# A change to a kernel

A Trainium2 kernel in Tile. Each change is traced through the code before it is run; then its result is given, and at the end why.

## The inputs

The reference program's inputs, by name, type and shape:

~~~text
L0_attn_hidden_states: float32 [2, 512, 512]
L0_attn_Wq: float32 [512, 4096]
L0_attn_bq: float32 [4096]
L0_attn_Wk: float32 [512, 4096]
L0_attn_bk: float32 [4096]
L0_attn_Wv: float32 [512, 4096]
L0_attn_bv: float32 [4096]
L0_attn_Wo: float32 [4096, 512]
L0_attn_bo: float32 [512]
L0_attn_gq: float32 [4096]
L0_attn_gk: float32 [4096]
L0_ffn_W_base: float32 [512, 512]
L0_ffn_b_base: float32 [512]
L0_ffn_W_gate: float32 [8, 512]
L0_ffn_W_thr: float32 [1, 512]
L0_ffn_b_thr: float32 [1]
L0_ffn_A: float32 [8, 16, 512]
L0_ffn_B: float32 [8, 512, 16]
~~~

## The kernel

This version passes the check below.

~~~python
from contextlib import ExitStack
import concourse.bass as bass
import concourse.tile as tile
from concourse import mybir
from concourse.bass import ts
from concourse.bass_isa import ReduceOp
from concourse.masks import make_identity
from concourse._compat import with_exitstack
F32 = mybir.dt.float32
AF = mybir.ActivationFunctionType
ALU = mybir.AluOpType
AX = mybir.AxisListType
P = 128
S = 512
D = 512
H = 32
INNER = H * P
NT = S // P
NK = D // P
GH = 4
E, R = 8, 16
ET = mybir.EngineType
IN_ORDER = {ET.PE, ET.DVE, ET.Activation, ET.Pool}
LN_EPS = 1e-5
RMS_EPS = 1e-6
@with_exitstack
def kernel_body(ctx: ExitStack, tc: tile.TileContext, x, wq, wk, wv, wo, vecs, rows, wbase, gates, bexp, out):
    nc = tc.nc
    B = x.shape[0]
    N = H * B
    const = ctx.enter_context(tc.tile_pool(name="const", bufs=1))
    xpool = ctx.enter_context(tc.tile_pool(name="xpool", bufs=B * NT))
    npool = ctx.enter_context(tc.tile_pool(name="npool", bufs=B * NK))
    vpool = ctx.enter_context(tc.tile_pool(name="vpool", bufs=2 * B * NT))
    qpool = ctx.enter_context(tc.tile_pool(name="qpool", bufs=5))
    kpool = ctx.enter_context(tc.tile_pool(name="kpool", bufs=5))
    opool = ctx.enter_context(tc.tile_pool(name="opool", bufs=GH * B + 10))
    spool = ctx.enter_context(tc.tile_pool(name="spool", bufs=3))
    tmp = ctx.enter_context(tc.tile_pool(name="tmp", bufs=6))
    wpool = ctx.enter_context(tc.tile_pool(name="wpool", bufs=4))
    small = ctx.enter_context(tc.tile_pool(name="small", bufs=4))
    psum = ctx.enter_context(tc.tile_pool(name="psum", bufs=4, space=bass.MemoryType.PSUM))
    dram = ctx.enter_context(tc.tile_pool(name="dram", bufs=1, space=bass.MemoryType.DRAM))
    def tt(name):
        return tmp.tile([P, 512], F32, tag="tmp", name=name)
    def wide(name):
        return spool.tile([P, NT, 512], F32, tag="wide", name=name)
    turn_of = [0]
    def pt(name, tag=None):
        if tag is None:
            tag = ("ps", "aux")[turn_of[0] % 2]
            turn_of[0] += 1
        return psum.tile([P, 512], F32, tag=tag, name=name)
    def load_x(b, t, name):
        xt = xpool.tile([P, D], F32, tag="x", name=f"{name}{b}_{t}")
        nc.sync.dma_start(out=xt, in_=x[b, ts(t, P), :])
        return xt
    def load_w(src, name):
        w = wpool.tile([P, 4, 512], F32, tag="w", name=name)
        nc.sync.dma_start(out=w, in_=src.rearrange("(c p) f -> p c f", p=P))
        return w
    xs = [[load_x(b, t, "x") for t in range(NT)] for b in range(B)]
    wq0 = load_w(wq[:, ts(0, GH * P)], "w_q0")
    ident = const.tile([P, P], F32, tag="ident", name="ident")
    make_identity(nc, ident)
    ones = const.tile([P, P], F32, tag="ones", name="ones")
    nc.gpsimd.memset(ones, 1.0)
    epst = const.tile([P, 3], F32, tag="epst", name="epst")
    nc.gpsimd.memset(epst[:, 0:1], LN_EPS)
    nc.gpsimd.memset(epst[:, 1:2], RMS_EPS)
    nc.gpsimd.memset(epst[:, 2:3], P * RMS_EPS)
    vec = const.tile([P, 5, H], F32, tag="vec", name="vec")
    nc.sync.dma_start(out=vec, in_=vecs)
    bq, bk, bv = (vec[:, i, :] for i in range(3))
    row = const.tile([P, 2 * D + 1], F32, tag="row", name="row")
    nc.sync.dma_start(out=row, in_=rows.partition_broadcast(P))
    bo_b, bbase_b, bthr = row[:, 0:D], row[:, D : 2 * D], row[:, 2 * D : 2 * D + 1]
    nbthr = const.tile([P, 1], F32, tag="nbthr", name="nbthr")
    gate_sb = const.tile([P, NK, E * R + E + 1], F32, tag="gate", name="gate_sb")
    nc.sync.dma_start(out=gate_sb, in_=gates.rearrange("(c p) f -> p c f", p=P))
    bexp_sb = const.tile([P, D], F32, tag="bexp", name="bexp_sb")
    nc.sync.dma_start(out=bexp_sb, in_=bexp)
    def norms(srcs, name):
        waiting = []
        def ready():
            i, mv, rs = waiting.pop(0)
            nc.vector.reciprocal(rs, rs)
            shift = small.tile([P, 1], F32, tag="shift", name=f"shift_{name}_{i}")
            nc.vector.scalar_tensor_tensor(shift, mv[:, 0:1], -1.0, rs, ALU.mult, ALU.mult)
            return i, rs, shift
        for i, src in enumerate(srcs):
            st = small.tile([P, 6], F32, tag="st", name=f"st_{name}_{i}")
            mv = small.tile([P, 2], F32, tag="mv", name=f"mv_{name}_{i}")
            nc.vector.bn_stats(st, src)
            nc.vector.bn_aggr(mv, st)
            rs = small.tile([P, 1], F32, tag="rs", name=f"rs_{name}_{i}")
            nc.scalar.activation(rs, mv[:, 1:2], AF.Sqrt, bias=epst[:, 0:1], scale=1.0)
            waiting.append((i, mv, rs))
            if i > 0:
                yield ready()
        yield ready()
    def norm_transposed(tiles, name, tag):
        n = wide(f"n_{name}")
        pss = [pt(f"nt_{name}_{c}", tag) for c in range(NK)]
        for i, rs, shift in norms(tiles, name):
            nc.scalar.activation(n[:, i, :], tiles[i], AF.Identity, bias=shift, scale=rs)
            for c in range(NK):
                nc.tensor.transpose(pss[c][:, ts(i, P)], n[:, i, ts(c, P)], ident)
        outs = []
        for c in range(NK):
            o = npool.tile([P, 512], F32, tag="nT", name=f"nT_{name}_{c}")
            if c % 2 == 0:
                nc.vector.tensor_copy(o, pss[c])
            else:
                nc.scalar.copy(o, pss[c])
            outs.append(o)
        return outs
    def project(xTs, w_src, bias, name, pool, keep, accs, first=None):
        for g in range(H // GH):
            w = first if g == 0 and first is not None else load_w(w_src[:, ts(g, GH * P)], f"w_{name}{g}")
            turns = [(j, b) for j in range(GH) for b in range(B)]
            if first is not None and g == 0:
                turns.sort(key=lambda turn: turn[1])
            for j, b in turns:
                h = g * GH + j
                if b == len(xTs):
                    xTs.append(norm_transposed(xs[b], f"a{b}", "aux"))
                ps = pt(f"ps_{name}{b}_{h}")
                for c in range(NK):
                    nc.tensor.matmul(ps, w[:, c, ts(j, P)], xTs[b][c], start=(c == 0), stop=(c == NK - 1))
                o = pool.tile([P, 512], F32, tag=name, name=f"{name}{b}_{h}")
                nc.vector.tensor_scalar(o, ps, bias[:, h : h + 1], None, ALU.add)
                nc.sync.dma_start(out=keep[b, h], in_=o)
                if h == 0:
                    nc.scalar.activation(accs[b], o, AF.Square)
                else:
                    sq = tt(f"sq_{name}{b}_{h}")
                    nc.scalar.activation(sq, o, AF.Square)
                    nc.gpsimd.tensor_tensor(accs[b], accs[b], sq, ALU.add)
                yield h, b
    def attention():
        xTs = [norm_transposed(xs[0], "a0", "aux")]
        nc.vector.tensor_scalar(nbthr, bthr, -1.0, None, ALU.mult)
        gqk = const.tile([P, H], F32, tag="gqk", name="gqk")
        nc.vector.tensor_tensor(gqk, vec[:, 3, :], vec[:, 4, :], ALU.mult)
        same = const.tile([P, 4, 32], F32, tag="same", name="same")
        for i in range(4):
            rows32 = slice(32 * i, 32 * i + 32)
            for j in range(4):
                nc.vector.tensor_copy(same[rows32, j, :], ident[rows32, rows32])
        rqs = [const.tile([P, 512], F32, tag=f"rq{b}", name=f"rq{b}") for b in range(B)]
        rks = [const.tile([P, NT], F32, tag=f"rk{b}", name=f"rk{b}") for b in range(B)]
        keptq = dram.tile([B, H, P, 512], F32, tag="q", name="keptq")
        keptk = dram.tile([B, H, P, 512], F32, tag="k", name="keptk")
        accq = [xpool.tile([P, 512], F32, tag="x", name=f"accq{b}") for b in range(B)]
        acck = [xpool.tile([P, 512], F32, tag="x", name=f"acck{b}") for b in range(B)]
        for _ in project(xTs, wq, bq, "q", qpool, keptq, accq, wq0):
            pass
        for turn in project(xTs, wk, bk, "k", kpool, keptk, acck):
            if turn == (1, 0):
                for b in range(B):
                    ssq = pt(f"ssq{b}")
                    nc.tensor.matmul(ssq, ones, accq[b], start=True, stop=True)
                    nc.scalar.activation(rqs[b], ssq, AF.Sqrt, bias=epst[:, 1:2], scale=1.0 / INNER)
                    nc.vector.reciprocal(rqs[b], rqs[b])
        def key_scales(b):
            ssk = pt(f"ssk{b}")
            for t in range(NT):
                nc.tensor.matmul(ssk[:, t : t + 1], acck[b][:, ts(t, P)], ones[:, 0:1], start=True, stop=True)
            nc.scalar.activation(rks[b], ssk[:, 0:NT], AF.Sqrt, bias=epst[:, 2:3], scale=float(P) / INNER)
            nc.vector.reciprocal(rks[b], rks[b])
        vs, wvs, wos = {}, {}, {}
        def load_wv(g):
            if g < H // GH:
                wvs[g] = load_w(wv[:, ts(g, GH * P)], f"wv{g}")
        def load_wo(g):
            wos[g] = load_w(wo[ts(g, GH * P), :], f"wo{g}")
        def values(g, n):
            b, t = divmod(n, NT)
            ps = pt(f"psv{b}_{g}_{t}")
            for c in range(NK):
                nc.tensor.matmul(ps, xTs[b][c][:, ts(t, P)], wvs[g][:, c, :], start=(c == 0), stop=(c == NK - 1))
            v = vpool.tile([P, 512], F32, tag="v", name=f"v{b}_{g}_{t}")
            nc.scalar.copy(v, ps)
            vs[b, g, t] = v
        qs, kk = {}, {}
        def fetch(i):
            h, b = divmod(i, B)
            k = kpool.tile([P, 512], F32, tag="k", name=f"kh{b}_{h}")
            nc.sync.dma_start(out=k, in_=keptk[b, h])
            q = qpool.tile([P, 512], F32, tag="q", name=f"qh{b}_{h}")
            nc.sync.dma_start(out=q, in_=keptq[b, h])
            qs[i], kk[i] = q, k
        def scaled(i):
            h, b = divmod(i, B)
            nc.vector.scalar_tensor_tensor(qs[i], qs[i], gqk[:, h : h + 1], rqs[b], ALU.mult, ALU.mult)
        ss, ms = {}, {}
        def scores(i):
            h, b = divmod(i, B)
            s = wide(f"s{b}_{h}")
            for k in range(NT):
                ps = pt(f"pss{b}_{h}_{k}")
                nc.tensor.matmul(ps, kk[i][:, ts(k, P)], qs[i], start=True, stop=True)
                nc.scalar.activation(s[:, k, :], ps, AF.Copy, scale=rks[b][:, k : k + 1])
            m = tt(f"m{b}_{h}")
            nc.vector.tensor_tensor(m, s[:, 0, :], s[:, 1, :], ALU.max)
            nc.vector.tensor_tensor(m, m, s[:, 2, :], ALU.max)
            nc.vector.tensor_tensor(m, m, s[:, 3, :], ALU.max)
            top = tt(f"top{b}_{h}")
            nc.gpsimd.partition_all_reduce(top, m, P, ReduceOp.max)
            ss[i], ms[i] = s, top
        def sums(i):
            s = ss[i]
            d = tt(f"d{i}")
            nc.vector.tensor_tensor(d, s[:, 0, :], s[:, 1, :], ALU.add)
            nc.vector.tensor_tensor(d, d, s[:, 2, :], ALU.add)
            nc.vector.tensor_tensor(d, d, s[:, 3, :], ALU.add)
            return d
        def turned(i, d):
            dT = tt(f"dT{i}")
            nc.vector.transpose(dT, d)
            part = small.tile([P, 16], F32, tag="part", name=f"part{i}")
            nc.vector.tensor_reduce(part, dT.rearrange("p (j r) -> p j r", r=32), AX.X, ALU.add)
            return part
        def reciprocals(i, part):
            psd = pt(f"psd{i}")
            nc.tensor.matmul(psd[:, 0:16], same.rearrange("p i c -> p (i c)"), part, start=True, stop=True)
            inv = small.tile([P, 16], F32, tag="inv", name=f"inv{i}")
            nc.vector.reciprocal(inv, psd[:, 0:16])
            r = tt(f"r{i}")
            nc.vector.transpose(
                r.rearrange("p (j c) -> p j c", c=32), inv.unsqueeze(2).to_broadcast([P, 16, 32])
            )
            return r
        def exponentials(i):
            s, top = ss[i], ms[i]
            nc.vector.tensor_tensor(s, s, top.unsqueeze(1).to_broadcast([P, NT, 512]), ALU.subtract)
            nc.scalar.activation(s, s, AF.Exp)
        os = {}
        def weighted(i):
            h, b = divmod(i, B)
            g, j = divmod(h, GH)
            po = pt(f"o{b}_{h}")
            for k in range(NT):
                nc.tensor.matmul(po, vs[b, g, k][:, ts(j, P)], ss[i][:, k, :], start=(k == 0), stop=(k == NT - 1))
            return po
        def divided(i, po, r):
            h, b = divmod(i, B)
            o = opool.tile([P, 512], F32, tag="o", name=f"oh{b}_{h}")
            nc.vector.tensor_tensor(o, po, r, ALU.mult)
            nc.scalar.activation(o, o, AF.Identity, bias=bv[:, h : h + 1], scale=1.0)
            os[b, h] = o
        ys = [xpool.tile([P, 512], F32, tag="x", name=f"y{n}") for n in range(B * NT)]
        def outward(g, n, tag=None):
            b, t = divmod(n, NT)
            ps = pt(f"psy{b}_{g}_{t}", tag)
            for j in range(GH):
                o = os[b, g * GH + j]
                nc.tensor.matmul(ps, o[:, ts(t, P)], wos[g][:, j, :], start=(j == 0), stop=(j == GH - 1))
            return lambda: nc.vector.tensor_tensor(ys[n], ps, bo_b if g == 0 else ys[n], ALU.add)
        G = GH * B
        NG = H // GH
        v_tasks = {i: [] for i in range(N)}
        for k in range(NT):
            v_tasks[k // 2].append((0, NT + k))
        for k in range(G):
            v_tasks[2 + k * 6 // G].append((1, k))
        for i in range(G, N - G):
            v_tasks[i].append((i // G + 1, i % G))
        o_tasks = {i: [] for i in range(N)}
        early = G * (NG - 2) * 7 // 8
        for k in range(G * (NG - 1)):
            i = G + k * 8 // 7 if k < early else N - G + (k - early) * G // (G * (NG - 1) - early)
            o_tasks[i].append((k // G, k % G))
        load_wv(0)
        load_wv(1)
        for i in range(3):
            fetch(i)
        for i in range(2):
            scaled(i)
        for n in range(NT):
            if n >= 2:
                key_scales(n - 2)
            values(0, n)
        scores(0)
        exponentials(0)
        for i in range(N):
            g, n = divmod(i, G)
            if i + 3 < N:
                fetch(i + 3)
            if i + 2 < N:
                scaled(i + 2)
            if n == 4:
                load_wo(g)
                load_wv(g + 2)
            d = sums(i)
            if i + 1 < N:
                scores(i + 1)
            adds = [outward(*task) for task in o_tasks[i]]
            for task in v_tasks[i]:
                values(*task)
            part = turned(i, d)
            if i + 1 < N:
                exponentials(i + 1)
            for add in adds:
                add()
            po = weighted(i)
            divided(i, po, reciprocals(i, part))
        again = [[kpool.tile([P, 512], F32, tag="k", name=f"xr{b}_{t}") for t in range(NT)] for b in range(B)]
        for b in range(B):
            for t in range(NT):
                nc.sync.dma_start(out=again[b][t], in_=x[b, ts(t, P), :])
        wb = load_w(wbase, "wb")
        adds = [outward(NG - 1, n, "ps") for n in range(NT)]
        for add in adds:
            add()
        adds = [outward(NG - 1, NT + n, "aux") for n in range(NT)]
        for b in range(B):
            x2 = ys[b * NT : (b + 1) * NT]
            for _ in residual(again[b], x2, f"r{b}"):
                pass
            if b == 0:
                first = ffn(0, x2, wb)
                next(first)
                for add in adds:
                    add()
                next(first)
            else:
                second = ffn(1, x2, wb)
                for part in (second, first, first, second, second):
                    next(part)
                for _ in first:
                    pass
                for _ in second:
                    pass
    def residual(xts, ys, name):
        waiting = []
        def add():
            i, rs = waiting.pop(0)
            nc.vector.scalar_tensor_tensor(ys[i], ys[i], rs, xts[i], ALU.mult, ALU.add)
            return i
        for i, rs, shift in norms(ys, name):
            nc.scalar.activation(xts[i], xts[i], AF.Identity, bias=shift, scale=1.0)
            if waiting:
                yield add()
            waiting.append((i, rs))
        yield add()
    def ffn(b, xs, w):
        xT = norm_transposed(xs, f"f{b}", "ps" if b == 0 else "aux")
        yield
        hs = tmp.tile([P, NT, E * R + E + 1], F32, tag="hs", name=f"hs{b}", bufs=1)
        for t in range(NT):
            ps = pt(f"hg{b}_{t}", "aux")
            for c in range(NK):
                nc.tensor.matmul(
                    ps[:, 0 : E * R + E + 1], xT[c][:, ts(t, P)], gate_sb[:, c, :], start=(c == 0), stop=(c == NK - 1)
                )
            nc.scalar.copy(hs[:, t, :], ps[:, 0 : E * R + E + 1])
        pss = []
        for t in range(NT):
            ps = pt(f"f{b}_{t}", "ps")
            for c in range(NK):
                nc.tensor.matmul(ps, xT[c][:, ts(t, P)], w[:, c, :], start=(c == 0), stop=False)
            pss.append(ps)
        yield
        def sm(name, n=NT):
            return small.tile([P, n], F32, tag=name, name=f"{name}{b}", bufs=1)
        def per_token(v):
            return v.unsqueeze(2).to_broadcast([P, NT, E])
        gl = hs[:, :, E * R : E * R + E]
        mx = sm("gmx")
        nc.vector.tensor_reduce(mx, gl, AX.X, ALU.max)
        ew = small.tile([P, NT, E], F32, tag="ew", name=f"ew{b}", bufs=1)
        nc.vector.tensor_tensor(ew, gl, per_token(mx), ALU.subtract)
        nc.scalar.activation(ew, ew, AF.Exp)
        thr = sm("thr")
        nc.scalar.activation(thr, hs[:, :, E * R + E], AF.Exp, bias=nbthr, scale=-1.0)
        nc.vector.tensor_scalar(thr, thr, 8.0, 8.0, ALU.mult, ALU.add)
        nc.vector.reciprocal(thr, thr)
        se = sm("gse")
        nc.vector.tensor_reduce(se, ew, AX.X, ALU.add)
        nc.vector.reciprocal(se, se)
        nc.vector.tensor_tensor(ew, ew, per_token(se), ALU.mult)
        nc.vector.tensor_tensor(ew, ew, per_token(thr), ALU.subtract)
        nc.vector.tensor_scalar(ew, ew, 0.0, None, ALU.max)
        ws = sm("gws")
        nc.vector.tensor_reduce(ws, ew, AX.X, ALU.add)
        iz = sm("giz")
        nc.vector.tensor_scalar(iz, ws, 0.0, None, ALU.is_equal)
        nc.vector.tensor_tensor(ws, ws, iz, ALU.add)
        nc.vector.reciprocal(ws, ws)
        nc.vector.tensor_scalar(ws, ws, 2.0, None, ALU.mult)
        nc.vector.tensor_tensor(ew, ew, per_token(ws), ALU.mult)
        pst = pt(f"hT{b}", "aux")
        for t in range(NT):
            hw = tt(f"hw{b}_{t}")
            nc.vector.tensor_tensor(
                hw[:, 0 : E * R].rearrange("p (e r) -> p e r", r=R),
                hs[:, t, 0 : E * R].rearrange("p (e r) -> p e r", r=R),
                ew[:, t, :].unsqueeze(2).to_broadcast([P, E, R]),
                ALU.mult,
            )
            nc.tensor.transpose(pst[:, ts(t, P)], hw[:, 0:P], ident)
        yield
        hT = tt(f"hwT{b}")
        nc.scalar.copy(hT, pst)
        zs = []
        for t in range(NT):
            nc.tensor.matmul(pss[t], hT[:, ts(t, P)], bexp_sb, start=False, stop=True)
            z = vpool.tile([P, 512], F32, tag="v", name=f"z{b}_{t}")
            nc.vector.tensor_tensor(z, pss[t], bbase_b, ALU.add)
            zs.append(z)
        yield
        for t in residual(xs, zs, f"z{b}"):
            nc.sync.dma_start(out=out[b, ts(t, P), :], in_=zs[t])
    with tc.manual_schedule(engines=IN_ORDER):
        attention()
def kernel(
    L0_attn_hidden_states, L0_attn_Wq, L0_attn_bq, L0_attn_Wk, L0_attn_bk, L0_attn_Wv, L0_attn_bv, L0_attn_Wo,
    L0_attn_bo, L0_attn_gq, L0_attn_gk, L0_ffn_W_base, L0_ffn_b_base, L0_ffn_W_gate, L0_ffn_W_thr, L0_ffn_b_thr,
    L0_ffn_A, L0_ffn_B,
):
    import numpy as np
    import concourse.bacc as bacc
    from concourse.bass_utils import run_bass_kernel_spmd
    head_vectors = [L0_attn_bq, L0_attn_bk, L0_attn_bv, L0_attn_gq, L0_attn_gk]
    arrays = {
        "x": L0_attn_hidden_states,
        "wq": L0_attn_Wq,
        "wk": L0_attn_Wk,
        "wv": L0_attn_Wv,
        "wo": L0_attn_Wo,
        "vecs": np.stack([np.asarray(v).reshape(H, P).T for v in head_vectors], axis=1),
        "rows": np.concatenate([np.asarray(v).reshape(-1) for v in (L0_attn_bo, L0_ffn_b_base, L0_ffn_b_thr)]),
        "wbase": np.asarray(L0_ffn_W_base).T,
        "gates": np.concatenate(
            [np.asarray(L0_ffn_A).reshape(E * R, D), np.asarray(L0_ffn_W_gate), np.asarray(L0_ffn_W_thr)], axis=0
        ).T,
        "bexp": np.asarray(L0_ffn_B).transpose(0, 2, 1).reshape(E * R, D),
    }
    arrays = {f"in_{k}": np.ascontiguousarray(v) for k, v in arrays.items()}
    shape = arrays["in_x"].shape
    nc = bacc.Bacc("TRN2", target_bir_lowering=False, num_devices=1)
    args = [nc.dram_tensor(k, v.shape, mybir.dt.from_np(v.dtype), kind="ExternalInput").ap() for k, v in arrays.items()]
    args.append(nc.dram_tensor("out", shape, F32, kind="ExternalOutput").ap())
    with tile.TileContext(nc) as tc:
        kernel_body(tc, *args)
    r = run_bass_kernel_spmd(nc, [arrays], core_ids=[0])
    return r.results[0]["out"]
~~~

## The check

Each version is built for the chip and then run in the instruction-level simulator with its race detector on. The run must end, and the outputs must be finite and agree with the reference within bounds. A version can fail by a data race, a semaphore race, a deadlock, NaN or inf, wrong values, a read of memory that it has not written, or a refusal by the build. The simulator fills memory that was never written with NaN and refuses most reads of bytes that still belong to an earlier tile. Tile gives a tile its slot at its first write; tiles of one tag take their slots in the order in which the code first writes them, while other ready work may be reordered; a deadlock over slots is found when the kernel is built.

## Change 1, to the kernel above

~~~diff
--- before.py
+++ after.py
@@ -115,21 +115,46 @@
                 nc.scalar.copy(o, pss[c])
             outs.append(o)
         return outs
-    def project(xTs, w_src, bias, name, pool, keep, accs, first=None):
-        for g in range(H // GH):
-            w = first if g == 0 and first is not None else load_w(w_src[:, ts(g, GH * P)], f"w_{name}{g}")
-            turns = [(j, b) for j in range(GH) for b in range(B)]
-            if first is not None and g == 0:
-                turns.sort(key=lambda turn: turn[1])
-            for j, b in turns:
+    def token_sums(xTs):
+        (b11, b21), (b12, b22) = ((xT[0:2], xT[2:4]) for xT in xTs)
+        first, second = wide("t12"), wide("t34")
+        t1, t2, t3, t4 = first[:, 0:2], first[:, 2:4], second[:, 0:2], second[:, 2:4]
+        for c in range(2):
+            nc.vector.tensor_tensor(t1[:, c], b12[c], b11[c], ALU.subtract)
+            nc.vector.tensor_tensor(t2[:, c], b22[c], t1[:, c], ALU.subtract)
+            nc.vector.tensor_tensor(t3[:, c], b22[c], b12[c], ALU.subtract)
+            nc.vector.tensor_tensor(t4[:, c], b21[c], t2[:, c], ALU.subtract)
+        return [[t[:, c] for c in range(2)] for t in (t1, t2, t3, t4)]
+    def weight_sums(w, name):
+        a11, a12, a21, a22 = w[:, 0:2, 0:256], w[:, 2:4, 0:256], w[:, 0:2, 256:512], w[:, 2:4, 256:512]
+        out = [vpool.tile([P, 2, 256], F32, tag="v", name=f"s{i + 1}_{name}") for i in range(4)]
+        s1, s2, s3, s4 = out
+        nc.gpsimd.tensor_tensor(s1, a21, a22, ALU.add)
+        nc.gpsimd.tensor_tensor(s2, s1, a11, ALU.subtract)
+        nc.gpsimd.tensor_tensor(s3, a11, a21, ALU.subtract)
+        nc.gpsimd.tensor_tensor(s4, a12, s2, ALU.subtract)
+        return [a11, a12, a22] + out
+    def project(xTs, sums, w_src, bias, step, name, pool, keep, accs, w):
+        G = H // GH
+        parts = weight_sums(w, f"{name}0")
+        for g in range(G):
+            a11, a12, a22, s1, s2, s3, s4 = parts
+            if g + 1 < G:
+                w = load_w(w_src[:, ts(g + 1, GH * P)], f"w_{name}{g + 1}")
+                parts = weight_sums(w, f"{name}{g + 1}")
+            def product(i, a, x, j):
+                ps = pt(f"p{i}_{name}{g}_{j}")
+                for c in range(2):
+                    nc.tensor.matmul(ps, a[:, c, ts(j, P)], x[c], start=(c == 0), stop=(c == 1))
+                return ps
+            def column(v, j):
+                return v[:, g * GH + j : g * GH + j + 1]
+            def tile_of(what, j):
+                return opool.tile([P, 512], F32, tag="o", name=f"{what}_{name}{g}_{j}")
+            def head(b, j):
+                return pool.tile([P, 512], F32, tag=name, name=f"{name}{b}_{g * GH + j}")
+            def keep_it(o, b, j):
                 h = g * GH + j
-                if b == len(xTs):
-                    xTs.append(norm_transposed(xs[b], f"a{b}", "aux"))
-                ps = pt(f"ps_{name}{b}_{h}")
-                for c in range(NK):
-                    nc.tensor.matmul(ps, w[:, c, ts(j, P)], xTs[b][c], start=(c == 0), stop=(c == NK - 1))
-                o = pool.tile([P, 512], F32, tag=name, name=f"{name}{b}_{h}")
-                nc.vector.tensor_scalar(o, ps, bias[:, h : h + 1], None, ALU.add)
                 nc.sync.dma_start(out=keep[b, h], in_=o)
                 if h == 0:
                     nc.scalar.activation(accs[b], o, AF.Square)
@@ -137,7 +162,45 @@
                     sq = tt(f"sq_{name}{b}_{h}")
                     nc.scalar.activation(sq, o, AF.Square)
                     nc.gpsimd.tensor_tensor(accs[b], accs[b], sq, ALU.add)
-                yield h, b
+            two = range(2)
+            u1 = [tile_of("u1", j) for j in two]
+            for j in two:
+                ps = product(1, a11, xTs[0][0:2], j)
+                nc.scalar.activation(u1[j], ps, AF.Identity, bias=column(bias, j), scale=1.0)
+            for j in two:
+                ps = product(2, a12, xTs[0][2:4], j)
+                o = head(0, j)
+                nc.vector.tensor_tensor(o, ps, u1[j], ALU.add)
+                keep_it(o, 0, j)
+            if len(xTs) < B:
+                xTs.append(norm_transposed(xs[1], "a1", "aux"))
+                sums.extend(token_sums(xTs))
+            t1, t2, t3, t4 = sums
+            u2 = [tile_of("u2", j) for j in two]
+            for j in two:
+                ps = product(6, s2, t2, j)
+                nc.vector.tensor_tensor(u2[j], ps, u1[j], ALU.add)
+            u3 = [tile_of("u3", j) for j in two]
+            for j in two:
+                ps = product(7, s3, t3, j)
+                nc.vector.scalar_tensor_tensor(u3[j], ps, column(step, j), u2[j], ALU.add, ALU.add)
+            for j in two:
+                ps = product(4, a22, t4, j)
+                o = head(0, j + 2)
+                nc.vector.tensor_tensor(o, ps, u3[j], ALU.add)
+                keep_it(o, 0, j + 2)
+            for j in two:
+                ps = product(5, s1, t1, j)
+                o = head(1, j + 2)
+                nc.vector.tensor_tensor(o, ps, u3[j], ALU.add)
+                nc.vector.tensor_tensor(u2[j], ps, u2[j], ALU.add)
+                keep_it(o, 1, j + 2)
+            for j in two:
+                ps = product(3, s4, xTs[1][2:4], j)
+                o = head(1, j)
+                nc.vector.tensor_tensor(o, ps, u2[j], ALU.add)
+                keep_it(o, 1, j)
+            yield g
     def attention():
         xTs = [norm_transposed(xs[0], "a0", "aux")]
         nc.vector.tensor_scalar(nbthr, bthr, -1.0, None, ALU.mult)
@@ -154,10 +217,16 @@
         keptk = dram.tile([B, H, P, 512], F32, tag="k", name="keptk")
         accq = [xpool.tile([P, 512], F32, tag="x", name=f"accq{b}") for b in range(B)]
         acck = [xpool.tile([P, 512], F32, tag="x", name=f"acck{b}") for b in range(B)]
-        for _ in project(xTs, wq, bq, "q", qpool, keptq, accq, wq0):
+        steps = const.tile([P, 2, H], F32, tag="steps", name="steps")
+        for i in range(2):
+            of, to = (v.rearrange("p (g j) -> p g j", j=GH) for v in (vec[:, i, :], steps[:, i, :]))
+            nc.vector.tensor_tensor(to[:, :, 0:2], of[:, :, 2:4], of[:, :, 0:2], ALU.subtract)
+        sums4 = []
+        for _ in project(xTs, sums4, wq, bq, steps[:, 0, :], "q", qpool, keptq, accq, wq0):
             pass
-        for turn in project(xTs, wk, bk, "k", kpool, keptk, acck):
-            if turn == (1, 0):
+        wk0 = load_w(wk[:, ts(0, GH * P)], "w_k0")
+        for g in project(xTs, sums4, wk, bk, steps[:, 1, :], "k", kpool, keptk, acck, wk0):
+            if g == 0:
                 for b in range(B):
                     ssq = pt(f"ssq{b}")
                     nc.tensor.matmul(ssq, ones, accq[b], start=True, stop=True)
~~~

### Trace

1. Inventory of the diff.
- Hunk 1a drops the old `project` and adds `token_sums`: two `wide` tiles from `spool` (3 slots), read from the `nT` tiles.
- Hunk 1b adds `weight_sums`: four `vpool` tiles, tag `v`, shape [P, 2, 256], written by GpSimd.
- Hunk 1c is the new `project`: products in PSUM tags `ps`/`aux`, six `opool` tiles per group, heads in `qpool`/`kpool`, and a helper `keep_it` over `keep` and `accs`.
- Hunk 2 is the group schedule: p1, p2, p6, p7, p4, p5, p3, then `yield g`.
- Hunk 3 adds `steps` (const, [P, 2, H]), `sums4` and `wk0`, and moves the `ssq` trigger to `g == 0`.

2. Is the algebra right? With heads 0,1 and 2,3 as output blocks, and chunks 0:2 and 2:4 as contraction blocks, a21 is `w[:, 0:2, 256:512]` and b21 is `xTs[0][2:4]`. The sums are s1 = a21+a22, s2 = s1-a11, s3 = a11-a21, s4 = a12-s2, t1 = b12-b11, t2 = b22-t1, t3 = b22-b12, t4 = b21-t2. This t4 is the negative of Winograd's usual one, so block 21 needs u3 + p4, and the line adds: `nc.vector.tensor_tensor(o, ps, u3[j], ALU.add)`. Block 11 = p1+p2, block 12 = p1+p6+p5+p3, block 22 = p1+p6+p7+p5. All four are right as formulas.

3. Does each head get its own bias once? u1 carries bias j and u2 inherits it. u3 adds `column(step, j)` = bias[j+2]-bias[j], leaving bias j+2. Heads (1, j) use u2 plus p5, with bias j. Columns 2:4 of each group in `steps` are never written, but j is only 0 or 1, so they are never read.

4. Does `wide` fit its three slots? First writes in order are n_a0, n_a1, t12, t34. The fourth needs n_a0's slot, whose readers are the transposes already issued. t12 and t34 then last until the k projection ends, and no other `wide` tile is written meanwhile. There is no cycle here.

5. Other slots. `v`: 2 x 256 x 4 = 2048 bytes, the same as [P, 512]; two groups of four live against 16 slots. `o`: six per group against 18. `w`: the current and next group are live, two of four. `steps` adds 256 bytes per partition, a small growth.

6. PSUM: each product is issued and its reader follows before the next product. When `norm_transposed(xs[1], "a1", "aux")` claims four `aux` banks, p1 and p2 have readers issued ahead of it on ScalarE and VectorE. p5's bank is read twice, both times on VectorE, before p3. Each pair of matmuls has `start=(c == 0)`, which resets the bits of its own bank. No reader is stranded.

7. Operand legality: GpSimd in `weight_sums` touches only SBUF, as the Trainium skill's PSUM page requires. Every VectorE combination with a product has one PSUM tensor and one SBUF tensor, within that page's limit of one PSUM tensor input. The bias and step columns are [P, 1] scalars.

8. Who writes `accs[b]` first? The helper says:
`if h == 0: nc.scalar.activation(accs[b], o, AF.Square)`, else `sq` is made and `nc.gpsimd.tensor_tensor(accs[b], accs[b], sq, ALU.add)`. Initialisation therefore relies on head 0 coming first for each batch.
Group 0, batch 0 calls in order: `keep_it(o, 0, j)` with j = 0, 1 gives h = 0, 1; then `keep_it(o, 0, j + 2)` gives h = 2, 3. Head 0 is first, so accq0 is written before it is read.

9. Group 0, batch 1, run the same way. The p5 loop comes first: j = 0 calls `keep_it(o, 1, j + 2)`, so h = 2. That is not 0, so the else branch executes on accq1. The next trip gives h = 3. Only then does the p3 loop call `keep_it(o, 1, j)` with j = 0, h = 0, the Square write.
Has anything written accq1 before h = 2? The tile is created by `xpool.tile([P, 512], F32, tag="x", name=f"accq{b}")`, and no memset or copy touches it. Its first accessor is the GpSimd add, which names it both as output and as input.

10. What do those bytes hold? `xpool` has B * NT = 8 slots and the eight x tiles took all of them. accq0 and accq1 reuse slots of finished x tiles. At its first write, the add, accq1 gets such a slot, and the same instruction reads 512 columns of it that accq1 never wrote; they are an old x tile's data. GpSimd keeps this order in the manual schedule, so no schedule puts the Square ahead of it.

11. Later consequence: h = 0 overwrites accq1 with its own square, dropping heads 2 and 3 of group 0 from the batch 1 sum; head 1 is added afterwards. A middle group such as g = 4 has h = 16..19 and only adds, as does the last, h = 28..31. The sum would cover 30 of 32 heads, a finite shift in `rqs[1]`. The k projection repeats both effects with acck1. This is met after the bad read.

12. The `ssq` block at `g == 0` of the k loop runs after all q groups have issued, so accq's adds precede its matmuls by dependency. `sums4` is already filled when k starts, and `len(xTs) < B` is then false.

13. Weighing: the algebra, biases, slots and banks hold. The certain fault is the reordered batch 1 heads: h = 2 accumulates into accq1 before h = 0 initialises it. The read of another tile's bytes comes first on every schedule and should be refused; the lost squares rank second. The forecast is a failure by a read of data that the tile never wrote.

Verdict before the run: it reads memory that it has not written, or goes out of bounds (chance of passing: 3 in 100).

### Result

The version read memory that it had not written, or went out of bounds.

~~~text
RuntimeError: Attempt to read data for sbuf tensor accq1_229 (id: 51) accessed memory that's potentially conflicting with
  - x0_1_95 (line 55, id: 7)
~~~

## Trying a fix

Step 9 found this fault: `accq1` (id 51) is read by the head 2 add before its first Square. The message's other tile, `x0_1` (id 7, line 55), is the earlier owner of those bytes, as step 10 explains. The patch initialises at each batch's first head.

~~~diff
--- before.py
+++ after.py
@@ -157,5 +157,5 @@
                 h = g * GH + j
                 nc.sync.dma_start(out=keep[b, h], in_=o)
-                if h == 0:
+                if h == 2 * b:
                     nc.scalar.activation(accs[b], o, AF.Square)
                 else:
~~~

The test `h == 2 * b` picks head 0 for batch 0 and head 2 for batch 1, the first `keep_it` call of each. Every other head adds, so all 32 squares count, in q and in k. No tile or slot is added. What remains is a second fault hidden so far: rounding from the longer chains of sums. It looks unlikely. Chance of passing: 89 in 100.

The patched version passed the check.

The pass confirms that initialising batch 1 at head 2 ends the refused read in q, that the k projection, which the failed run did not reach, meets no such refusal, and that the outputs stay within bounds; the patched version was not run on a chip. It cures the fault and gives up no part of the change. The test `h == 2 * b` is tied to the present order of the p2 and p5 loops, so a later reorder could bring the fault back. The rounding failure that the forecast allowed for did not appear.

## Why change 1 failed

The rule that decides the case is that the simulator refuses most reads of bytes that still belong to an earlier tile, and it comes from the check. An instruction that names a tile as output and as input does not count as having initialised it. In the old kernel both loop orders, sorted by batch or not, reached h = 0 first in each batch, so `if h == 0:` was enough.

A chip would be harmed too, by the code: the stale data is overwritten when h = 0 writes its square, but two squares are lost with it, in `rqs[1]` and in `rks[1]`. The size of that error is not run.

The trace in hindsight. Steps 9 and 10 decided it: the order of the calls for batch 1, and the old x slot under the accumulator.

Step 10 gives a false reason: "GpSimd keeps this order in the manual schedule". The Square is a ScalarE instruction, so GpSimd's own order does not hold it back; what does is the tracked dependency of its write of accq1 on the earlier add. The conclusion stands.

The lost squares of step 11 come from the same test, and the patched version restores them with the same line. Its pass also supports the sums, biases, slots and banks of steps 2 to 7 in the simulator.

To carry over. When a change reorders the heads that feed a running sum, list the first call for each accumulator and check that the branch which initialises it is taken there, not at one head index assumed for all batches.
